# A change to a kernel

A Trainium2 kernel in raw Bass. Each change is traced through the code before it is run; then its result is given, and at the end why.

## The inputs

From the reference program:

~~~python
kernel_name = 'mk_perceiver_d1_seqx_r2_18a80c'
~~~

The reference program's inputs, by name, type and shape:

~~~text
x: float32 [4, 128, 512]
ctx_768: float32 [4, 2048, 384]
L0_xattn_Wq: float32 [512, 512]
L0_xattn_bq: float32 [512]
L0_xattn_Wk: float32 [384, 512]
L0_xattn_bk: float32 [512]
L0_xattn_Wv: float32 [384, 512]
L0_xattn_bv: float32 [512]
L0_attn_W_dq: float32 [512, 128]
L0_attn_W_uq: float32 [128, 512]
L0_attn_q_ln_g: float32 [128]
L0_attn_q_ln_b: float32 [128]
L0_attn_W_dkv: float32 [512, 128]
L0_attn_W_ukv: float32 [128, 1024]
L0_attn_kv_ln_g: float32 [128]
L0_attn_kv_ln_b: float32 [128]
L0_attn_W_o: float32 [512, 512]
L0_ffn_gate_w: float32 [16, 512]
L0_ffn_bias_e: float32 [16]
L0_ffn_up_w: float32 [16, 256, 512]
L0_ffn_down_w: float32 [16, 512, 256]
L0_ffn_shared_up: float32 [1024, 512]
L0_ffn_shared_down: float32 [512, 1024]
~~~

## The kernel

This version passes the check below. Parts that the changes do not touch are left out, as marked.

~~~python
from contextlib import ExitStack
import numpy as np
import concourse.bass as bass
from concourse import mybir
P = 128
F32 = mybir.dt.float32
F32R = mybir.dt.float32r
U8 = mybir.dt.uint8
ALU = mybir.AluOpType
ACT = mybir.ActivationFunctionType
AX = mybir.AxisListType
SHARED_BLOCKS = 4
def layer_program(nc, x, ctx_in, wq, wkT, wv, wd, wu, woT, experts, bq, bk, bv, gate, bias_e,
                  gammas_betas, out):
    NB, S, D = x.shape
    NKEY, TD = ctx_in.shape[1:]
    DC = D // P
    TC = TD // P
    CHUNK = 512
    KT = CHUNK // P
    NCH = NKEY // CHUNK
    G = NB * NCH
    HEADS = 16
    DH = D // HEADS
    ROWS = P // DH
    HT = HEADS // ROWS
    NX = experts.shape[0]
    NE = gate.shape[2]
    NSH = NX - NE
    IC = 2
    HALF = DC * IC * P
    T = NB * S
    GROUPS, PER, TOP_GROUPS, TOP_K, ROUTED_SCALE = 4, 4, 2, 4, 2.5
    EPS = 1e-5
    XSCALE = float(D) ** -0.5
    HSCALE = float(DH) ** -0.5
    RING = 8
    NW = 6
    W_Q, W_K, W_V, W_D, W_U, W_O = range(NW)
    assert S == P and HALF == IC * D and NE == GROUPS * PER and wd.shape[2] == 2 * P
    assert NB == 4 and HT == 4 and ROWS == 4 and NCH == KT == 4 and NSH == SHARED_BLOCKS
    with ExitStack() as es:
        def sb(name, shape, dt=F32):
            return es.enter_context(nc.sbuf_tensor(name, shape, dt))
        def sem(name):
            return es.enter_context(nc.semaphore(name))
        ident = sb("ident", [P, P])
        upper = sb("upper", [P, P])
        lowest = sb("lowest", [P, 1])
# ... lines 50 to 60 left out
        res = sb("res", [P, NB, D])
# ... lines 62 to 64 left out
        raw = sb("raw", [P, 2, 2 * HALF])
        UW = sb("UW", [P, 4 * HALF], F32R)
        DW = sb("DW", [P, 4 * HALF], F32R)
# ... lines 68 to 71 left out
        stats = sb("stats", [P, 3 * NB, 6])
# ... lines 73 to 86 left out
        hmax = sb("hmax", [P, NB, HEADS])
        hnb = sb("hnb", [P, NB, HEADS])
        hden = sb("hden", [P, NB, HEADS])
        hrd = sb("hrd", [P, NB, HEADS])
        wq_h, wq_l = UW[:, 0:2 * HALF], UW[:, 2 * HALF:4 * HALF]
        wk_h, wk_l = DW[:, 0:DC * TD], DW[:, DC * TD:2 * DC * TD]
        c_h = UW[:, 0:2 * T].rearrange("p (g t) -> p g t", g=2)
        c_l = UW[:, 2 * T:4 * T].rearrange("p (g t) -> p g t", g=2)
        oT_h, oT_l = DW[:, 0:TD], DW[:, TD:2 * TD]
        wd_h, wd_l = DW[:, 2 * HALF:3 * HALF], DW[:, 3 * HALF:4 * HALF]
# ... lines 97 to 99 left out
        RING_B, CT_B, QK_B, S_B, WT_B = RING * KT * TD * 4, 4 * TC * CHUNK * 4, 2 * TC * T * 4, 2 * NKEY * 4, 2 * CHUNK * 4
        sb("arena", [P, (RING_B + CT_B + QK_B + S_B + WT_B) // 4])
        ring_at = start
        ct_at = ring_at + RING_B
        qk_at = ct_at + CT_B
        s_at = qk_at + QK_B
        wt_at = s_at + S_B
        def at(name, shape, offset, dt=F32):
            return nc.alloc_sbuf_tensor_at(name, shape, dt, offset=offset)
# ... lines 109 to 117 left out
        wu_w = at("wu_w", [P, 2, 3 * D], qk_at, F32R)
        QT = at("QT", [P, HT, T], ring_at)
        KTr = at("KTr", [P, HT, T], ring_at + 8192)
        V = at("V", [P, NB, D], ring_at + 16384)
        hwT = at("hwT", [P, ROWS, HT * P], ring_at + 24576)
        masked_at = at("masked_at", [P, 2, HT * P], ring_at + 32768, U8)
        aT = at("aT", [P, 2, HT * P], ring_at + 34816, F32R)
        hw = at("hw", [P, 2, ROWS, HT * P], s_at)
# ... lines 126 to 147 left out
        cw_dram = nc.dram_tensor("cw_dram", (NE, T), F32, kind="Internal").ap()
        bank = [es.enter_context(nc.psum_tensor(f"bank{i}", [P, 512], F32)) for i in range(8)]
        x_in, small_in = sem("x_in"), sem("small_in")
# ... lines 151 to 153 left out
        w_hi, w_lo = sem("w_hi"), sem("w_lo")
        u_hi, u_lo, d_hi, d_lo = sem("u_hi"), sem("u_lo"), sem("d_hi"), sem("d_lo")
        var_ok, rstd_ok, xn_ok, xT_mm, xhi_ok, xlo_ok = (sem(n) for n in ("var_ok", "rstd_ok", "xn_ok", "xT_mm", "xhi_ok", "xlo_ok"))
# ... lines 157 to 161 left out
        oT_mm, oThi_ok, oTlo_ok, att_mm, down_mm, var2_ok, rstd2_ok, cqn_ok, cqT_mm, cf_ok, chi_ok, clo_ok = (sem(n) for n in (
            "oT_mm", "oThi_ok", "oTlo_ok", "att_mm", "down_mm", "var2_ok", "rstd2_ok", "cqn_ok", "cqT_mm", "cf_ok", "chi_ok", "clo_ok"))
        qkv_mm, qkv_act, qkv_dve, hs_mm, hnb_ok, exp_ok, hrd_ok, hw_ok, hwT_mm, hwT_ok, a_mm, ahi_ok, alo_ok, wo_mm = (sem(n) for n in (
            "qkv_mm", "qkv_act", "qkv_dve", "hs_mm", "hnb_ok", "exp_ok", "hrd_ok", "hw_ok", "hwT_mm", "hwT_ok", "a_mm", "ahi_ok", "alo_ok", "wo_mm"))
# ... lines 166 to 170 left out
        NSMALL = 7
        PAIRS = (NX - 2 - NSH) // 2
        def tok(b):
            return slice(b * S, (b + 1) * S)
        STEPS = G + 11
        def batch_at(step, first):
            b, r = divmod(step - first, NCH)
            return b if r == 0 and 0 <= b < NB else None
        block = es.enter_context(nc.Block())
        @block.sync
        def _(sp):
            sp.dma_start(res[:, 0:1, :], x[0:1].rearrange("b s d -> s b d")).then_inc(x_in, 16)
            sp.dma_start(raw[:, 0, :], wq[:, :, :].rearrange("p c n -> p (c n)")).then_inc(raw_in[0], 16)
            sp.dma_start(res[:, 1:NB, :], x[1:NB].rearrange("b s d -> s b d")).then_inc(x_in, 16)
            sp.dma_start(raw[:, 1, 0:DC * TD], wkT[:, :, :].rearrange("p c n -> p (c n)")).then_inc(raw_in[1], 16)
            sp.dma_start(bq_s[:], bq).then_inc(small_in, 16)
            sp.dma_start(bk_s[:], bk).then_inc(small_in, 16)
            sp.dma_start(bv_s[:], bv.partition_broadcast(P)).then_inc(small_in, 16)
            sp.dma_start(gate_s[:], gate).then_inc(small_in, 16)
            sp.dma_start(bias_s[:], bias_e.partition_broadcast(P)).then_inc(small_in, 16)
            for i in range(2):
                sp.dma_start(gb_s[:, i, :], gammas_betas[:, i, :]).then_inc(small_in, 16)
            def load_chunk(g):
                b, c = divmod(g, NCH)
                if g >= RING:
                    sp.wait_ge(o_mm, g - RING + 1)
                src = ctx_in[b, c * CHUNK:(c + 1) * CHUNK, :].rearrange("(p k) t -> p k t", k=KT)
                sp.dma_start(ring[:, g % RING], src).then_inc(ctx_at[g % RING], 16)
            def load_item(n, src, cols):
                sp.wait_ge(w_lo, n - 1)
                sp.dma_start(raw[:, n % 2, 0:cols], src.rearrange("p c n -> p (c n)")).then_inc(raw_in[n % 2], 16)
            for g in range(RING):
                load_chunk(g)
                if g == 3:
                    load_item(W_V, wv, TC * D)
                if g == 5:
                    load_item(W_D, wd, DC * 2 * P)
            load_item(W_U, wu, 3 * D)
            load_item(W_O, woT, DC * D)
            for g in range(RING, G):
                load_chunk(g)
            def load_expert(e, parity):
                sp.dma_start(raw[:, parity, :], experts[bass.ds(e, 1)].rearrange("e p n -> p (e n)")).then_inc(raw_in[parity], 16)
            sp.wait_ge(w_lo, NW - 1)
            load_expert(0, 0)
            sp.wait_ge(w_lo, NW)
            load_expert(1, 1)
            def load_next(e, parity):
                sp.wait_ge(u_lo, e + 1)
                sp.wait_ge(d_lo, e + 1)
                load_expert(e + 2, parity)
            for e in range(NSH):
                load_next(e, e % 2)
            sp.wait_ge(cwT_ok, 1)
            sp.dma_start(cw_dram, cwT[:, :]).then_inc(cw_out, 16)
            sp.wait_ge(cw_out, 16)
            for i in range(4):
                k = NE // 4
                sp.dma_start(cwb[:, i * k:(i + 1) * k, :], cw_dram[i * k:(i + 1) * k, :].partition_broadcast(P)).then_inc(cwb_in[i], 16)
            with sp.Fori(0, PAIRS) as i:
                for p in range(2):
                    load_next(i * 2 + NSH + p, p)
            for b in range(NB):
                sp.wait_ge(y_ok, b + 1)
                sp.dma_start(out[b], y[:, b, :]).then_inc(y_out, 16)
            sp.wait_ge(y_out, 16 * NB)
        @block.gpsimd
        def _(pool):
            nc.gpsimd.memset(ident[:], 0.0).then_inc(pool_link, 1)
            nc.gpsimd.memset(upper[:], 0.0).then_inc(pool_link, 1)
            nc.gpsimd.memset(earlier[:], 1.0).then_inc(pool_link, 1)
            nc.gpsimd.memset(lowest[:], -3.4e38).then_inc(consts, 1)
            nc.gpsimd.memset(mhalf[:], -0.5).then_inc(consts, 1)
            pool.wait_ge(pool_link, 3)
            nc.gpsimd.affine_select(out=ident[:], in_=ident[:], compare_op=ALU.not_equal, fill=1.0, base=0,
                                    pattern=[[-1, P]], channel_multiplier=1).then_inc(consts, 1)
            nc.gpsimd.affine_select(out=upper[:], in_=upper[:], compare_op=ALU.is_ge, fill=1.0, base=0,
                                    pattern=[[-1, P]], channel_multiplier=1).then_inc(consts, 1)
            nc.gpsimd.affine_select(out=earlier[:], in_=earlier[:], compare_op=ALU.is_gt, fill=0.0, base=0,
                                    pattern=[[1, NE], [-1, NE]], channel_multiplier=0).then_inc(consts, 1)
            pool.wait_ge(consts, 5)
            def inverse_root(n):
                pool.wait_ge(var_ok, n + 1)
                nc.gpsimd.tensor_tensor(rstd[:, n:n + 1], var[:, n:n + 1], mhalf[:, 0:1], ALU.pow).then_inc(rstd_ok, 1)
            for n in range(NB):
                inverse_root(n)
            for step in range(STEPS):
                if (b := batch_at(step, 11)) is not None:
                    inverse_root(NB + b)
                if (b := batch_at(step, 13)) is not None:
                    pool.wait_ge(var2_ok, b + 1)
                    nc.gpsimd.tensor_tensor(rstd2[:, b, :], var2[:, b, :], mhalf[:, 0:2], ALU.pow).then_inc(rstd2_ok, 1)
            for b in range(NB + 1):
                if b < NB:
                    for r in range(ROWS):
                        pool.wait_ge(hrd_ok, b * ROWS + r + 1)
                        w3 = hw[:, b % 2, r, :].rearrange("p (j k) -> p j k", j=HT)
                        rd = hrd[:, b, r * HT:(r + 1) * HT].unsqueeze(2).to_broadcast([P, HT, P])
                        nc.gpsimd.tensor_tensor(w3, w3, rd, ALU.mult).then_inc(hw_ok, 1)
                if b >= 1:
                    inverse_root(2 * NB + b - 1)
        @block.scalar
        def _(act_e):
            copy = nc.scalar.copy
            def item_hi(n, dst, cols):
                act_e.wait_ge(raw_in[n % 2], 16 * (n // 2 + 1))
                copy(dst, raw[:, n % 2, 0:cols]).then_inc(w_hi, 1)
            def up_hi(pair, p):
                act_e.wait_ge(raw_in[p], (pair + NW // 2 + 1) * 16)
                copy(u_w[p][0], raw[:, p, 0:HALF]).then_inc(u_hi, 1)
            def down_hi(e, p):
                copy(d_w[p][0], raw[:, p, HALF:2 * HALF]).then_inc(d_hi, 1)
            def rows_hi(n, src):
                act_e.wait_ge(xT_mm, n + 1)
                copy(xT_h[:, :, tok(n % NB)], src[:, :].rearrange("p (c t) -> p c t", c=DC)).then_inc(xhi_ok, 1)
# ... lines 286 to 297 left out
            for step in range(STEPS):
# ... lines 299 to 309 left out
                if step == 19:
                    act_e.wait_ge(s_mm, G)
                    item_hi(W_U, wu_w[:, 0, :], 3 * D)
                if step == 21:
                    item_hi(W_O, wo_w[:, 0, :], DC * D)
                if (b := batch_at(step, 14)) is not None:
                    act_e.wait_ge(cf_ok, b + 1)
                    copy(c_h[:, :, tok(b)], cf[:, :, :]).then_inc(chi_ok, 1)
                if (b := batch_at(step, 12)) is not None:
                    rows_hi(NB + b, bank[7])
# ... lines 320 to 326 left out
                if 0 <= g < G:
                    act_e.wait_ge(wT_mm, g + 1)
                    if g >= 2:
                        act_e.wait_ge(o_mm, g - 1)
                    copy(wT[:, g % 2, :], bank[5][:]).then_inc(wT_ok, 1)
                if (b := batch_at(step, 10)) is not None:
                    act_e.wait_ge(oT_mm, b + 1)
                    copy(oT_h, bank[7][:, 0:TD]).then_inc(oThi_ok, 1)
            def qkv_dst(n):
                return QT[:, n, :] if n < HT else KTr[:, n - HT, :] if n < 2 * HT else V[:, n - 2 * HT, :]
            for n in range(0, 2 * HT + NB, 2):
                act_e.wait_ge(qkv_mm, n + 1)
                copy(qkv_dst(n), bank[n % 6][:]).then_inc(qkv_act, 1)
            for b in range(NB + 2):
                for r in range(ROWS):
                    if b < NB:
                        act_e.wait_ge(hnb_ok, b * ROWS + r + 1)
                        for j in range(HT):
                            i = r * HT + j
                            e = nc.scalar.activation(hw[:, b % 2, r, j * P:(j + 1) * P], bank[r][:, j * P:(j + 1) * P],
                                                     ACT.Exp, bias=hnb[:, b, i:i + 1], scale=HSCALE,
                                                     accum_out=hden[:, b, i:i + 1])
                        e.then_inc(exp_ok, 1)
                    if 1 <= b <= NB:
                        act_e.wait_ge(hwT_mm, (b - 1) * ROWS + r + 1)
                        copy(hwT[:, r, :], bank[4 + r % 2][:]).then_inc(hwT_ok, 1)
                if b >= 2:
                    rows_hi(2 * NB + b - 2, bank[7])
                if 1 <= b <= NB:
                    act_e.wait_ge(a_mm, b)
                    copy(aT[:, 0, :], bank[6][:]).then_inc(ahi_ok, 1)
                if b in (2, 3):
                    up_hi(0, b % 2)
                    down_hi(b - 2, b % 2)
            act_e.wait_ge(lg_mm, 1)
            nc.scalar.activation(r_exp[:].rearrange("p b e -> p (b e)"), bank[0][:, 0:NB * NE], ACT.Exp, scale=-1.0).then_inc(rexp_ok, 1)
            def squares(e, p):
                for m in range(IC):
                    act_e.wait_ge(up_mm, IC * e + m + 1)
                    nc.scalar.activation(act[:, p, m, :], bank[4 + IC * p + m][:], ACT.Relu).then_inc(relu_ok, 1)
                    act_e.wait_ge(relu_ok, IC * e + m + 1)
                    nc.scalar.activation(act[:, p, m, :], act[:, p, m, :], ACT.Square).then_inc(sq_ok, 1)
# ... lines 369 to 386 left out
        def _(dve):
            V_ = nc.vector
            links = [0]
            def link(ins):
                links[0] += 1
                ins.then_inc(dve_link, 1)
                dve.wait_ge(dve_link, links[0])
            def f32(ap):
                return ap.bitcast(F32)
            def item_lo(n, hi, lo, cols):
                dve.wait_ge(w_hi, n + 1)
                V_.tensor_tensor(lo, raw[:, n % 2, 0:cols], f32(hi), ALU.subtract).then_inc(w_lo, 1)
            def up_lo(e, p):
                dve.wait_ge(u_hi, e + 1)
                V_.tensor_tensor(u_w[p][1], raw[:, p, 0:HALF], f32(u_w[p][0]), ALU.subtract).then_inc(u_lo, 1)
            def down_lo(e, p):
                dve.wait_ge(d_hi, e + 1)
                V_.tensor_tensor(d_w[p][1], raw[:, p, HALF:2 * HALF], f32(d_w[p][0]), ALU.subtract).then_inc(d_lo, 1)
            def norm(n):
                b = n % NB
                link(V_.bn_stats(stats[:, n, :], res[:, b, :]))
                link(V_.bn_aggr(mv[:, n, :], stats[:, n, :]))
                V_.tensor_scalar(var[:, n:n + 1], mv[:, n, 1:2], EPS, None, ALU.add).then_inc(var_ok, 1)
                if n >= 2:
                    dve.wait_ge(xT_mm, n - 1)
                dve.wait_ge(rstd_ok, n + 1)
                V_.tensor_scalar(xn[:, n % 2, :], res[:, b, :], mv[:, n, 0:1], rstd[:, n:n + 1],
                                 ALU.subtract, ALU.mult).then_inc(xn_ok, 1)
            def rows_lo(n, src):
                dve.wait_ge(xhi_ok, n + 1)
                V_.tensor_tensor(xT_l[:, :, tok(n % NB)], src[:, :].rearrange("p (c t) -> p c t", c=DC),
                                 f32(xT_h[:, :, tok(n % NB)]), ALU.subtract).then_inc(xlo_ok, 1)
            dve.wait_ge(x_in, 32)
            for b in range(NB):
                norm(b)
# ... lines 422 to 442 left out
            for step in range(STEPS):
# ... lines 444 to 453 left out
                if step == 19:
                    item_lo(W_U, wu_w[:, 0, :], wu_w[:, 1, :], 3 * D)
                if step == 21:
                    item_lo(W_O, wo_w[:, 0, :], wo_w[:, 1, :], DC * D)
                if (b := batch_at(step, 14)) is not None:
# ... lines 459 to 501 left out
                if (b := batch_at(step, 10)) is not None:
                    dve.wait_ge(oThi_ok, b + 1)
                    V_.tensor_tensor(oT_l, bank[7][:, 0:TD], f32(oT_h), ALU.subtract).then_inc(oTlo_ok, 1)
            def qkv_dst(n):
                return QT[:, n, :] if n < HT else KTr[:, n - HT, :] if n < 2 * HT else V[:, n - 2 * HT, :]
            for n in range(1, 2 * HT + NB, 2):
                dve.wait_ge(qkv_mm, n + 1)
                V_.tensor_copy(qkv_dst(n), bank[n % 6][:]).then_inc(qkv_dve, 1)
            def mask_and_max(b, r):
                i = b * ROWS + r
                s3 = bank[r][:].rearrange("p (j k) -> p j k", j=HT)
                out3 = masked_at[:, i % 2, :].rearrange("p (j k) -> p j k", j=HT)
                dve.wait_ge(hs_mm, i + 1)
                link(V_.scalar_tensor_tensor(out=out3, in0=s3, scalar=0.0, in1=upper[:].unsqueeze(1).to_broadcast([P, HT, P]),
                                             op0=ALU.is_equal, op1=ALU.max))
                link(V_.copy_predicated(bank[r][:], masked_at[:, i % 2, :], lowest[:, 0:1].to_broadcast([P, HT * P])))
                link(V_.tensor_reduce(out=hmax[:, b, r * HT:(r + 1) * HT], in_=s3, op=ALU.max, axis=AX.X))
                V_.tensor_scalar(hnb[:, b, r * HT:(r + 1) * HT], hmax[:, b, r * HT:(r + 1) * HT], -HSCALE, None,
                                 ALU.mult).then_inc(hnb_ok, 1)
            def inverse_sums(b, r):
                dve.wait_ge(exp_ok, b * ROWS + r + 1)
                V_.reciprocal(hrd[:, b, r * HT:(r + 1) * HT], hden[:, b, r * HT:(r + 1) * HT]).then_inc(hrd_ok, 1)
            for b in range(NB + 2):
                if b < NB:
                    mask_and_max(b, 0)
                    for r in range(1, ROWS):
                        mask_and_max(b, r)
                        inverse_sums(b, r - 1)
                    inverse_sums(b, ROWS - 1)
                if b >= 2:
                    rows_lo(2 * NB + b - 2, bank[7])
                if 1 <= b <= NB:
                    dve.wait_ge(ahi_ok, b)
                    V_.tensor_tensor(aT[:, 1, :], bank[6][:], f32(aT[:, 0, :]), ALU.subtract).then_inc(alo_ok, 1)
                    dve.wait_ge(wo_mm, b)
                    link(V_.tensor_tensor(res[:, b - 1, :], bank[7][:], res[:, b - 1, :], ALU.add))
                    norm(2 * NB + b - 1)
                if b in (2, 3):
                    up_lo(b - 2, b % 2)
                    down_lo(b - 2, b % 2)
            def flat(t):
                return t[:].rearrange("p b e -> p (b e)")
            def ranks(dst, c1, c2, v, n):
                mine = v[:].unsqueeze(3).to_broadcast([P, NB, n, n])
                other = v[:].unsqueeze(2).to_broadcast([P, NB, n, n])
                V_.tensor_tensor(c1[:], other, mine, ALU.is_gt)
                link(V_.tensor_tensor(c2[:], other, mine, ALU.is_equal))
                link(V_.tensor_tensor(c2[:], c2[:], earlier[:, 0:n, 0:n].unsqueeze(1).to_broadcast([P, NB, n, n]), ALU.mult))
                link(V_.tensor_tensor(c1[:], c1[:], c2[:], ALU.add))
                link(V_.tensor_reduce(out=dst[:], in_=c1[:], op=ALU.add, axis=AX.X))
# ... lines 552 to 573 left out
            def gated(e, p, routed):
                for m in range(IC):
                    k = IC * e + m + 1
                    dve.wait_ge(sq_ok, k)
                    a = act[:, p, m, :]
                    if routed:
                        V_.tensor_tensor(a, a, cwb[:, bass.ds(e - NSH, 1), :].rearrange("p e t -> p (e t)"), ALU.mult).then_inc(weighted, 1)
                        dve.wait_ge(weighted, k - IC * NSH)
                    V_.tensor_copy(gh[:, p, m, :], a).then_inc(ghi_ok, 1)
                    dve.wait_ge(ghi_ok, k)
                    V_.tensor_tensor(gl[:, p, m, :], a, f32(gh[:, p, m, :]), ALU.subtract).then_inc(g_ok, 1)
# ... lines 585 to 613 left out
        def _(pe):
            mm = nc.tensor.matmul
            def split_mm(dst, a, b, start, stop):
                mm(dst, a[0], b[1], start=start, stop=False)
                mm(dst, a[0], b[0], start=False, stop=False)
                return mm(dst, a[1], b[0], start=False, stop=stop)
            def rows_T(n, dst):
                pe.wait_ge(xn_ok, n + 1)
                for c in range(DC):
                    last = nc.tensor.transpose(dst[:, c * P:(c + 1) * P], xn[:, n % 2, c * P:(c + 1) * P], ident[:])
                last.then_inc(xT_mm, 1)
# ... lines 625 to 722 left out
            pe.wait_ge(clo_ok, NB)
            pe.wait_ge(w_lo, W_U + 1)
            for n in range(2 * HT + NB):
                if n >= 6:
                    pe.wait_ge(qkv_dve if n % 2 else qkv_act, (n - 6) // 2 + 1)
                if n < 2 * HT:
                    i, o = n // HT, n * P
                    last = split_mm(bank[n % 6][:], (wu_w[:, 0, o:o + P], wu_w[:, 1, o:o + P]), (c_h[:, i, :], c_l[:, i, :]), True, True)
                else:
                    b = n - 2 * HT
                    last = split_mm(bank[n % 6][:], (c_h[:, 1, tok(b)], c_l[:, 1, tok(b)]),
                                    (wu_w[:, 0, 2 * D:3 * D], wu_w[:, 1, 2 * D:3 * D]), True, True)
                last.then_inc(qkv_mm, 1)
            pe.wait_ge(qkv_act, HT + NB // 2)
            pe.wait_ge(qkv_dve, HT + NB // 2)
            def attend(b, r):
                pe.wait_ge(hwT_ok, b * ROWS + r + 1)
                if r == 0 and b >= 1:
                    pe.wait_ge(alo_ok, b)
                rows = slice(r * DH, (r + 1) * DH)
                for j in range(HT):
                    h = j * ROWS + r
                    last = mm(bank[6][rows, j * P:(j + 1) * P], V[:, b, h * DH:(h + 1) * DH], hwT[:, r, j * P:(j + 1) * P],
                              start=True, stop=True)
                return last
            for b in range(NB + 2):
                if b < NB:
                    for r in range(ROWS):
                        rows = slice(r * DH, (r + 1) * DH)
                        if b >= 1:
                            pe.wait_ge(exp_ok, (b - 1) * ROWS + r + 1)
                        for j in range(HT):
                            last = mm(bank[r][:, j * P:(j + 1) * P], QT[rows, j, tok(b)], KTr[rows, j, tok(b)], start=True, stop=True)
                        last.then_inc(hs_mm, 1)
                if b >= 2:
                    rows_T(2 * NB + b - 2, bank[7])
                if 1 <= b <= NB:
                    a = b - 1
                    for r in range(ROWS):
                        i = a * ROWS + r
                        pe.wait_ge(hw_ok, i + 1)
                        if i >= 2:
                            pe.wait_ge(hwT_ok, i - 1)
                        for j in range(HT):
                            last = nc.tensor.transpose(bank[4 + r % 2][:, j * P:(j + 1) * P], hw[:, a % 2, r, j * P:(j + 1) * P], ident[:])
                        last.then_inc(hwT_mm, 1)
                        if r >= 1:
                            attend(a, r - 1)
                    attend(a, ROWS - 1).then_inc(a_mm, 1)
                    pe.wait_ge(w_lo, W_O + 1)
                    pe.wait_ge(alo_ok, a + 1)
                    if a >= 1:
                        pe.wait_ge(xlo_ok, 2 * NB + a)
                    for j in range(HT):
                        last = split_mm(bank[7][:], (aT[:, 0, j * P:(j + 1) * P], aT[:, 1, j * P:(j + 1) * P]),
                                        (wo_w[:, 0, j * D:(j + 1) * D], wo_w[:, 1, j * D:(j + 1) * D]), j == 0, j == HT - 1)
                    last.then_inc(wo_mm, 1)
            pe.wait_ge(xlo_ok, 3 * NB)
            for b in range(NB):
# ... lines 782 to 785 left out
            def up(e, p, first=False):
                pe.wait_ge(u_lo, e + 1)
                for m in range(IC):
                    if not first:
                        pe.wait_ge(relu_ok, IC * (e - 2) + m + 1)
                    for c in range(DC):
                        o = c * IC * P + m * P
                        last = split_mm(bank[4 + IC * p + m][:], (u_w[p][0][:, o:o + P], u_w[p][1][:, o:o + P]),
                                        (xT_h[:, c, :], xT_l[:, c, :]), c == 0, c == DC - 1)
                    last.then_inc(up_mm, 1)
# ... lines 796 to 832 left out
def kernel(**inputs):
# ... lines 834 to 836 left out
    D = a["x"].shape[2]
    def rows(w):
        return w.reshape(-1, P, w.shape[1]).transpose(1, 0, 2)
# ... lines 840 to 868 left out
    aps = [nc.dram_tensor(f"in_{k}", v.shape, mybir.dt.from_np(v.dtype), kind="ExternalInput").ap() for k, v in arrays.items()]
    out = nc.dram_tensor("out_y", a["x"].shape, F32, kind="ExternalOutput").ap()
# ... lines 871 to 874 left out
~~~

## The check

Each version is built for the chip and then run in the instruction-level simulator with its race detector on. The run must end, and the outputs must be finite and agree with the reference within bounds. A version can fail by a data race, a semaphore race, a deadlock, NaN or inf, wrong values, a read of memory that it has not written, or a refusal by the build. The simulator fills memory that was never written with NaN and refuses most reads of bytes that still belong to an earlier tile. The race detector takes semaphore waits and drains, with what follows from them, as order. Queue order serves between TensorE's matmuls and transposes, except in the row-tile case below; on another engine it does not order a compute instruction's write after an earlier compute instruction's read, whatever the distance. It also counts as data races, when nothing orders them, two engines on one PSUM bank and 32-partition quadrant, reads included; two matmuls from different row tiles of one tiling mode into one bank and quadrant; and two Pool instructions in which different Q7 cores both read or both write the same 16 partitions, the cores being counted from each operand's start partition. A wait on an engine's compute instruction covers its earlier compute instructions. Most reads of SBUF or PSUM bytes last written under another tensor's name are refused, padding included.

## Change 1, to the kernel above

~~~diff
--- before.py
+++ after.py
@@ -93,6 +93,8 @@
         c_h = UW[:, 0:2 * T].rearrange("p (g t) -> p g t", g=2)
         c_l = UW[:, 2 * T:4 * T].rearrange("p (g t) -> p g t", g=2)
         oT_h, oT_l = DW[:, 0:TD], DW[:, TD:2 * TD]
+        wuq = [DW[:, 2 * TD + i * D:2 * TD + (i + 1) * D] for i in range(2)]
+        wukv = [UW[:, 2 * HALF + i * 2 * D:2 * HALF + (i + 1) * 2 * D] for i in range(2)]
         wd_h, wd_l = DW[:, 2 * HALF:3 * HALF], DW[:, 3 * HALF:4 * HALF]
         u_w = [[UW[:, (2 * p + i) * HALF:(2 * p + i + 1) * HALF] for i in range(2)] for p in range(2)]
         d_w = [[DW[:, (2 * p + i) * HALF:(2 * p + i + 1) * HALF] for i in range(2)] for p in range(2)]
@@ -115,14 +117,11 @@
         sc = at("sc", [P, 2, NKEY], s_at)
         wT = at("wT", [P, 2, CHUNK], wt_at)
         wo_w = at("wo_w", [P, 2, DC * D], ct_at, F32R)
-        wu_w = at("wu_w", [P, 2, 3 * D], qk_at, F32R)
-        QT = at("QT", [P, HT, T], ring_at)
-        KTr = at("KTr", [P, HT, T], ring_at + 8192)
-        V = at("V", [P, NB, D], ring_at + 16384)
-        hwT = at("hwT", [P, ROWS, HT * P], ring_at + 24576)
-        masked_at = at("masked_at", [P, 2, HT * P], ring_at + 32768, U8)
-        aT = at("aT", [P, 2, HT * P], ring_at + 34816, F32R)
-        hw = at("hw", [P, 2, ROWS, HT * P], s_at)
+        qkv = at("qkv", [P, 2, 3, D], ring_at)
+        hwT = at("hwT", [P, 2, HT * P], qk_at)
+        aT = at("aT", [P, 2, HT * P], qk_at + 4096, F32R)
+        masked_at = at("masked_at", [P, 2, HT * P], qk_at + 8192, U8)
+        hw = at("hw", [P, ROWS, HT * P], s_at)
         cwb = at("cwb", [P, NE, T], ring_at)
         act = at("act", [P, 2, IC, T], ring_at + 32768)
         gh = at("gh", [P, 2, IC, T], ct_at, F32R)
@@ -147,7 +146,7 @@
         r_c2 = at("r_c2", [P, NB, NE, NE], s_at + 4096)
         cw_dram = nc.dram_tensor("cw_dram", (NE, T), F32, kind="Internal").ap()
         bank = [es.enter_context(nc.psum_tensor(f"bank{i}", [P, 512], F32)) for i in range(8)]
-        x_in, small_in = sem("x_in"), sem("small_in")
+        x_in, small_in = [sem(f"x_in{b}") for b in range(NB)], sem("small_in")
         raw_in = [sem("raw_in0"), sem("raw_in1")]
         ctx_at = [sem(f"ctx_in{i}") for i in range(RING)]
         consts = sem("consts")
@@ -161,8 +160,8 @@
             "cT_mm", "cThi_ok", "cTlo_ok", "s_mm", "s_ok", "xnb_ok", "w_ok", "wT_mm", "wT_ok", "o_mm", "o_ok"))
         oT_mm, oThi_ok, oTlo_ok, att_mm, down_mm, var2_ok, rstd2_ok, cqn_ok, cqT_mm, cf_ok, chi_ok, clo_ok = (sem(n) for n in (
             "oT_mm", "oThi_ok", "oTlo_ok", "att_mm", "down_mm", "var2_ok", "rstd2_ok", "cqn_ok", "cqT_mm", "cf_ok", "chi_ok", "clo_ok"))
-        qkv_mm, qkv_act, qkv_dve, hs_mm, hnb_ok, exp_ok, hrd_ok, hw_ok, hwT_mm, hwT_ok, a_mm, ahi_ok, alo_ok, wo_mm = (sem(n) for n in (
-            "qkv_mm", "qkv_act", "qkv_dve", "hs_mm", "hnb_ok", "exp_ok", "hrd_ok", "hw_ok", "hwT_mm", "hwT_ok", "a_mm", "ahi_ok", "alo_ok", "wo_mm"))
+        qkv_mm, qkv_ok, hs_mm, hnb_ok, exp_ok, hrd_ok, hw_ok, hwT_mm, hwT_ok, a_mm, ahi_ok, alo_ok, wo_mm = (sem(n) for n in (
+            "qkv_mm", "qkv_ok", "hs_mm", "hnb_ok", "exp_ok", "hrd_ok", "hw_ok", "hwT_mm", "hwT_ok", "a_mm", "ahi_ok", "alo_ok", "wo_mm"))
         lg_mm, rexp_ok, cw_ok, cwT_mm, cwT_ok, cw_out = (sem(n) for n in ("lg_mm", "rexp_ok", "cw_ok", "cwT_mm", "cwT_ok", "cw_out"))
         cwb_in = [sem(f"cwb_in{i}") for i in range(4)]
         up_mm, relu_ok, sq_ok, g_ok, acc_mm, y_mm, y_ok, y_out = (sem(n) for n in (
@@ -172,16 +171,27 @@
         PAIRS = (NX - 2 - NSH) // 2
         def tok(b):
             return slice(b * S, (b + 1) * S)
-        STEPS = G + 11
+        Q_STEP = G
+        U_STEP = Q_STEP + 2
+        UNITS = NB * ROWS
+        STEPS = U_STEP + UNITS + 5
         def batch_at(step, first):
             b, r = divmod(step - first, NCH)
             return b if r == 0 and 0 <= b < NB else None
+        def unit_at(step, lag):
+            u = step - U_STEP - lag
+            return u if 0 <= u < UNITS else None
+        def experts_first(step, up, down):
+            if step >= STEPS - 4:
+                e, half = divmod(step - (STEPS - 4), 2)
+                (down if half else up)(e)
+        WO_STEP = U_STEP + ROWS - 1 + 4
         block = es.enter_context(nc.Block())
         @block.sync
         def _(sp):
-            sp.dma_start(res[:, 0:1, :], x[0:1].rearrange("b s d -> s b d")).then_inc(x_in, 16)
+            for b in range(NB):
+                sp.dma_start(res[:, b, :], x[b]).then_inc(x_in[b], 16)
             sp.dma_start(raw[:, 0, :], wq[:, :, :].rearrange("p c n -> p (c n)")).then_inc(raw_in[0], 16)
-            sp.dma_start(res[:, 1:NB, :], x[1:NB].rearrange("b s d -> s b d")).then_inc(x_in, 16)
             sp.dma_start(raw[:, 1, 0:DC * TD], wkT[:, :, :].rearrange("p c n -> p (c n)")).then_inc(raw_in[1], 16)
             sp.dma_start(bq_s[:], bq).then_inc(small_in, 16)
             sp.dma_start(bk_s[:], bk).then_inc(small_in, 16)
@@ -260,20 +270,21 @@
                 if (b := batch_at(step, 13)) is not None:
                     pool.wait_ge(var2_ok, b + 1)
                     nc.gpsimd.tensor_tensor(rstd2[:, b, :], var2[:, b, :], mhalf[:, 0:2], ALU.pow).then_inc(rstd2_ok, 1)
-            for b in range(NB + 1):
-                if b < NB:
-                    for r in range(ROWS):
-                        pool.wait_ge(hrd_ok, b * ROWS + r + 1)
-                        w3 = hw[:, b % 2, r, :].rearrange("p (j k) -> p j k", j=HT)
-                        rd = hrd[:, b, r * HT:(r + 1) * HT].unsqueeze(2).to_broadcast([P, HT, P])
-                        nc.gpsimd.tensor_tensor(w3, w3, rd, ALU.mult).then_inc(hw_ok, 1)
-                if b >= 1:
-                    inverse_root(2 * NB + b - 1)
+                if (u := unit_at(step, 0)) is not None:
+                    b, r = divmod(u, ROWS)
+                    pool.wait_ge(hrd_ok, u + 1)
+                    w3 = hw[:, r, :].rearrange("p (j k) -> p j k", j=HT)
+                    rd = hrd[:, b, r * HT:(r + 1) * HT].unsqueeze(2).to_broadcast([P, HT, P])
+                    nc.gpsimd.tensor_tensor(w3, w3, rd, ALU.mult).then_inc(hw_ok, 1)
+                if (b := batch_at(step, WO_STEP)) is not None:
+                    inverse_root(2 * NB + b)
         @block.scalar
         def _(act_e):
             copy = nc.scalar.copy
             def item_hi(n, dst, cols):
                 act_e.wait_ge(raw_in[n % 2], 16 * (n // 2 + 1))
+                if n == W_U:
+                    copy(wukv[0], raw[:, n % 2, D:3 * D])
                 copy(dst, raw[:, n % 2, 0:cols]).then_inc(w_hi, 1)
             def up_hi(pair, p):
                 act_e.wait_ge(raw_in[p], (pair + NW // 2 + 1) * 16)
@@ -307,11 +318,12 @@
                     item_hi(W_V, wv_w[:, 0, :], TC * D)
                 if step == 2:
                     item_hi(W_D, wd_h, HALF)
-                if step == 19:
+                if step == 4:
+                    item_hi(W_U, wuq[0], D)
+                if step == G + 1:
                     act_e.wait_ge(s_mm, G)
-                    item_hi(W_U, wu_w[:, 0, :], 3 * D)
-                if step == 21:
                     item_hi(W_O, wo_w[:, 0, :], DC * D)
+                experts_first(step, lambda e: up_hi(0, e), lambda e: down_hi(e, e))
                 if (b := batch_at(step, 14)) is not None:
                     act_e.wait_ge(cf_ok, b + 1)
                     copy(c_h[:, :, tok(b)], cf[:, :, :]).then_inc(chi_ok, 1)
@@ -332,32 +344,31 @@
                 if (b := batch_at(step, 10)) is not None:
                     act_e.wait_ge(oT_mm, b + 1)
                     copy(oT_h, bank[7][:, 0:TD]).then_inc(oThi_ok, 1)
-            def qkv_dst(n):
-                return QT[:, n, :] if n < HT else KTr[:, n - HT, :] if n < 2 * HT else V[:, n - 2 * HT, :]
-            for n in range(0, 2 * HT + NB, 2):
-                act_e.wait_ge(qkv_mm, n + 1)
-                copy(qkv_dst(n), bank[n % 6][:]).then_inc(qkv_act, 1)
-            for b in range(NB + 2):
-                for r in range(ROWS):
-                    if b < NB:
-                        act_e.wait_ge(hnb_ok, b * ROWS + r + 1)
-                        for j in range(HT):
-                            i = r * HT + j
-                            e = nc.scalar.activation(hw[:, b % 2, r, j * P:(j + 1) * P], bank[r][:, j * P:(j + 1) * P],
-                                                     ACT.Exp, bias=hnb[:, b, i:i + 1], scale=HSCALE,
-                                                     accum_out=hden[:, b, i:i + 1])
-                        e.then_inc(exp_ok, 1)
-                    if 1 <= b <= NB:
-                        act_e.wait_ge(hwT_mm, (b - 1) * ROWS + r + 1)
-                        copy(hwT[:, r, :], bank[4 + r % 2][:]).then_inc(hwT_ok, 1)
-                if b >= 2:
-                    rows_hi(2 * NB + b - 2, bank[7])
-                if 1 <= b <= NB:
-                    act_e.wait_ge(a_mm, b)
-                    copy(aT[:, 0, :], bank[6][:]).then_inc(ahi_ok, 1)
-                if b in (2, 3):
-                    up_hi(0, b % 2)
-                    down_hi(b - 2, b % 2)
+                for i in range(3):
+                    if (b := batch_at(step, Q_STEP + i)) is not None:
+                        act_e.wait_ge(qkv_mm, 3 * b + i + 1)
+                        copy(qkv[:, b % 2, i, :], bank[2][:]).then_inc(qkv_ok, 1)
+                if (u := unit_at(step, 2)) is not None:
+                    act_e.wait_ge(hwT_mm, u + 1)
+                    if u >= 2:
+                        act_e.wait_ge(a_mm, u - 1)
+                    copy(hwT[:, u % 2, :], bank[3][:]).then_inc(hwT_ok, 1)
+                if (u := unit_at(step, 0)) is not None:
+                    b, r = divmod(u, ROWS)
+                    act_e.wait_ge(hnb_ok, u + 1)
+                    if u >= ROWS:
+                        act_e.wait_ge(hwT_mm, u - ROWS + 1)
+                    for j in range(HT):
+                        i = r * HT + j
+                        e = nc.scalar.activation(hw[:, r, j * P:(j + 1) * P], bank[u % 2][:, j * P:(j + 1) * P],
+                                                 ACT.Exp, bias=hnb[:, b, i:i + 1], scale=HSCALE,
+                                                 accum_out=hden[:, b, i:i + 1])
+                    e.then_inc(exp_ok, 1)
+                if (b := batch_at(step, WO_STEP)) is not None:
+                    act_e.wait_ge(a_mm, ROWS * (b + 1))
+                    copy(aT[:, 0, :], bank[4][:]).then_inc(ahi_ok, 1)
+                if (b := batch_at(step, WO_STEP + 1)) is not None:
+                    rows_hi(2 * NB + b, bank[6])
             act_e.wait_ge(lg_mm, 1)
             nc.scalar.activation(r_exp[:].rearrange("p b e -> p (b e)"), bank[0][:, 0:NB * NE], ACT.Exp, scale=-1.0).then_inc(rexp_ok, 1)
             def squares(e, p):
@@ -395,6 +406,8 @@
                 return ap.bitcast(F32)
             def item_lo(n, hi, lo, cols):
                 dve.wait_ge(w_hi, n + 1)
+                if n == W_U:
+                    V_.tensor_tensor(wukv[1], raw[:, n % 2, D:3 * D], f32(wukv[0]), ALU.subtract)
                 V_.tensor_tensor(lo, raw[:, n % 2, 0:cols], f32(hi), ALU.subtract).then_inc(w_lo, 1)
             def up_lo(e, p):
                 dve.wait_ge(u_hi, e + 1)
@@ -402,23 +415,44 @@
             def down_lo(e, p):
                 dve.wait_ge(d_hi, e + 1)
                 V_.tensor_tensor(d_w[p][1], raw[:, p, HALF:2 * HALF], f32(d_w[p][0]), ALU.subtract).then_inc(d_lo, 1)
-            def norm(n):
-                b = n % NB
-                link(V_.bn_stats(stats[:, n, :], res[:, b, :]))
+            def moments(n):
+                link(V_.bn_stats(stats[:, n, :], res[:, n % NB, :]))
                 link(V_.bn_aggr(mv[:, n, :], stats[:, n, :]))
                 V_.tensor_scalar(var[:, n:n + 1], mv[:, n, 1:2], EPS, None, ALU.add).then_inc(var_ok, 1)
+            def normalise(n):
+                b = n % NB
                 if n >= 2:
                     dve.wait_ge(xT_mm, n - 1)
                 dve.wait_ge(rstd_ok, n + 1)
                 V_.tensor_scalar(xn[:, n % 2, :], res[:, b, :], mv[:, n, 0:1], rstd[:, n:n + 1],
                                  ALU.subtract, ALU.mult).then_inc(xn_ok, 1)
+            def norm(n):
+                moments(n)
+                normalise(n)
             def rows_lo(n, src):
                 dve.wait_ge(xhi_ok, n + 1)
                 V_.tensor_tensor(xT_l[:, :, tok(n % NB)], src[:, :].rearrange("p (c t) -> p c t", c=DC),
                                  f32(xT_h[:, :, tok(n % NB)]), ALU.subtract).then_inc(xlo_ok, 1)
-            dve.wait_ge(x_in, 32)
-            for b in range(NB):
-                norm(b)
+            def mask_and_max(u):
+                b, r = divmod(u, ROWS)
+                s3 = bank[u % 2][:].rearrange("p (j k) -> p j k", j=HT)
+                out3 = masked_at[:, u % 2, :].rearrange("p (j k) -> p j k", j=HT)
+                dve.wait_ge(hs_mm, u + 1)
+                link(V_.scalar_tensor_tensor(out=out3, in0=s3, scalar=0.0, in1=upper[:].unsqueeze(1).to_broadcast([P, HT, P]),
+                                             op0=ALU.is_equal, op1=ALU.max))
+                link(V_.copy_predicated(bank[u % 2][:], masked_at[:, u % 2, :], lowest[:, 0:1].to_broadcast([P, HT * P])))
+                link(V_.tensor_reduce(out=hmax[:, b, r * HT:(r + 1) * HT], in_=s3, op=ALU.max, axis=AX.X))
+                V_.tensor_scalar(hnb[:, b, r * HT:(r + 1) * HT], hmax[:, b, r * HT:(r + 1) * HT], -HSCALE, None,
+                                 ALU.mult).then_inc(hnb_ok, 1)
+            def inverse_sums(u):
+                b, r = divmod(u, ROWS)
+                dve.wait_ge(exp_ok, u + 1)
+                V_.reciprocal(hrd[:, b, r * HT:(r + 1) * HT], hden[:, b, r * HT:(r + 1) * HT]).then_inc(hrd_ok, 1)
+            for b in range(NB):
+                dve.wait_ge(x_in[b], 16)
+                moments(b)
+            for b in range(NB):
+                normalise(b)
             item_lo(W_Q, wq_h, wq_l, 2 * HALF)
             item_lo(W_K, wk_h, wk_l, DC * TD)
             for b in range(NB):
@@ -451,10 +485,11 @@
                     item_lo(W_V, wv_w[:, 0, :], wv_w[:, 1, :], TC * D)
                 if step == 2:
                     item_lo(W_D, wd_h, wd_l, HALF)
-                if step == 19:
-                    item_lo(W_U, wu_w[:, 0, :], wu_w[:, 1, :], 3 * D)
-                if step == 21:
+                if step == 4:
+                    item_lo(W_U, wuq[0], wuq[1], D)
+                if step == G + 1:
                     item_lo(W_O, wo_w[:, 0, :], wo_w[:, 1, :], DC * D)
+                experts_first(step, lambda e: up_lo(e, e), lambda e: down_lo(e, e))
                 if (b := batch_at(step, 14)) is not None:
                     dve.wait_ge(cqT_mm, b + 1)
                     for i in range(2):
@@ -502,43 +537,18 @@
                 if (b := batch_at(step, 10)) is not None:
                     dve.wait_ge(oThi_ok, b + 1)
                     V_.tensor_tensor(oT_l, bank[7][:, 0:TD], f32(oT_h), ALU.subtract).then_inc(oTlo_ok, 1)
-            def qkv_dst(n):
-                return QT[:, n, :] if n < HT else KTr[:, n - HT, :] if n < 2 * HT else V[:, n - 2 * HT, :]
-            for n in range(1, 2 * HT + NB, 2):
-                dve.wait_ge(qkv_mm, n + 1)
-                V_.tensor_copy(qkv_dst(n), bank[n % 6][:]).then_inc(qkv_dve, 1)
-            def mask_and_max(b, r):
-                i = b * ROWS + r
-                s3 = bank[r][:].rearrange("p (j k) -> p j k", j=HT)
-                out3 = masked_at[:, i % 2, :].rearrange("p (j k) -> p j k", j=HT)
-                dve.wait_ge(hs_mm, i + 1)
-                link(V_.scalar_tensor_tensor(out=out3, in0=s3, scalar=0.0, in1=upper[:].unsqueeze(1).to_broadcast([P, HT, P]),
-                                             op0=ALU.is_equal, op1=ALU.max))
-                link(V_.copy_predicated(bank[r][:], masked_at[:, i % 2, :], lowest[:, 0:1].to_broadcast([P, HT * P])))
-                link(V_.tensor_reduce(out=hmax[:, b, r * HT:(r + 1) * HT], in_=s3, op=ALU.max, axis=AX.X))
-                V_.tensor_scalar(hnb[:, b, r * HT:(r + 1) * HT], hmax[:, b, r * HT:(r + 1) * HT], -HSCALE, None,
-                                 ALU.mult).then_inc(hnb_ok, 1)
-            def inverse_sums(b, r):
-                dve.wait_ge(exp_ok, b * ROWS + r + 1)
-                V_.reciprocal(hrd[:, b, r * HT:(r + 1) * HT], hden[:, b, r * HT:(r + 1) * HT]).then_inc(hrd_ok, 1)
-            for b in range(NB + 2):
-                if b < NB:
-                    mask_and_max(b, 0)
-                    for r in range(1, ROWS):
-                        mask_and_max(b, r)
-                        inverse_sums(b, r - 1)
-                    inverse_sums(b, ROWS - 1)
-                if b >= 2:
-                    rows_lo(2 * NB + b - 2, bank[7])
-                if 1 <= b <= NB:
-                    dve.wait_ge(ahi_ok, b)
-                    V_.tensor_tensor(aT[:, 1, :], bank[6][:], f32(aT[:, 0, :]), ALU.subtract).then_inc(alo_ok, 1)
-                    dve.wait_ge(wo_mm, b)
-                    link(V_.tensor_tensor(res[:, b - 1, :], bank[7][:], res[:, b - 1, :], ALU.add))
-                    norm(2 * NB + b - 1)
-                if b in (2, 3):
-                    up_lo(b - 2, b % 2)
-                    down_lo(b - 2, b % 2)
+                if (u := unit_at(step, 0)) is not None:
+                    mask_and_max(u)
+                if (u := unit_at(step, 0)) is not None:
+                    inverse_sums(u)
+                if (b := batch_at(step, WO_STEP)) is not None:
+                    dve.wait_ge(ahi_ok, b + 1)
+                    V_.tensor_tensor(aT[:, 1, :], bank[4][:], f32(aT[:, 0, :]), ALU.subtract).then_inc(alo_ok, 1)
+                    dve.wait_ge(wo_mm, b + 1)
+                    link(V_.tensor_tensor(res[:, b, :], bank[5][:], res[:, b, :], ALU.add))
+                    norm(2 * NB + b)
+                if (b := batch_at(step, WO_STEP + 1)) is not None:
+                    rows_lo(2 * NB + b, bank[6])
             def flat(t):
                 return t[:].rearrange("p b e -> p (b e)")
             def ranks(dst, c1, c2, v, n):
@@ -720,63 +730,60 @@
                     for t in range(TC):
                         last = nc.tensor.transpose(bank[7][:, t * P:(t + 1) * P], onorm[:, t * P:(t + 1) * P], ident[:])
                     last.then_inc(oT_mm, 1)
-            pe.wait_ge(clo_ok, NB)
-            pe.wait_ge(w_lo, W_U + 1)
-            for n in range(2 * HT + NB):
-                if n >= 6:
-                    pe.wait_ge(qkv_dve if n % 2 else qkv_act, (n - 6) // 2 + 1)
-                if n < 2 * HT:
-                    i, o = n // HT, n * P
-                    last = split_mm(bank[n % 6][:], (wu_w[:, 0, o:o + P], wu_w[:, 1, o:o + P]), (c_h[:, i, :], c_l[:, i, :]), True, True)
-                else:
-                    b = n - 2 * HT
-                    last = split_mm(bank[n % 6][:], (c_h[:, 1, tok(b)], c_l[:, 1, tok(b)]),
-                                    (wu_w[:, 0, 2 * D:3 * D], wu_w[:, 1, 2 * D:3 * D]), True, True)
-                last.then_inc(qkv_mm, 1)
-            pe.wait_ge(qkv_act, HT + NB // 2)
-            pe.wait_ge(qkv_dve, HT + NB // 2)
-            def attend(b, r):
-                pe.wait_ge(hwT_ok, b * ROWS + r + 1)
-                if r == 0 and b >= 1:
-                    pe.wait_ge(alo_ok, b)
-                rows = slice(r * DH, (r + 1) * DH)
-                for j in range(HT):
-                    h = j * ROWS + r
-                    last = mm(bank[6][rows, j * P:(j + 1) * P], V[:, b, h * DH:(h + 1) * DH], hwT[:, r, j * P:(j + 1) * P],
-                              start=True, stop=True)
-                return last
-            for b in range(NB + 2):
-                if b < NB:
-                    for r in range(ROWS):
-                        rows = slice(r * DH, (r + 1) * DH)
-                        if b >= 1:
-                            pe.wait_ge(exp_ok, (b - 1) * ROWS + r + 1)
-                        for j in range(HT):
-                            last = mm(bank[r][:, j * P:(j + 1) * P], QT[rows, j, tok(b)], KTr[rows, j, tok(b)], start=True, stop=True)
-                        last.then_inc(hs_mm, 1)
-                if b >= 2:
-                    rows_T(2 * NB + b - 2, bank[7])
-                if 1 <= b <= NB:
-                    a = b - 1
-                    for r in range(ROWS):
-                        i = a * ROWS + r
-                        pe.wait_ge(hw_ok, i + 1)
-                        if i >= 2:
-                            pe.wait_ge(hwT_ok, i - 1)
-                        for j in range(HT):
-                            last = nc.tensor.transpose(bank[4 + r % 2][:, j * P:(j + 1) * P], hw[:, a % 2, r, j * P:(j + 1) * P], ident[:])
-                        last.then_inc(hwT_mm, 1)
-                        if r >= 1:
-                            attend(a, r - 1)
-                    attend(a, ROWS - 1).then_inc(a_mm, 1)
+                for i in range(3):
+                    if (b := batch_at(step, Q_STEP + i)) is None:
+                        continue
+                    pe.wait_ge(clo_ok, b + 1)
+                    pe.wait_ge(w_lo, W_U + 1)
+                    if b + i > 0:
+                        pe.wait_ge(qkv_ok, 3 * b + i)
+                    for j in range(HT):
+                        if i == 2:
+                            last = split_mm(bank[2][:], (c_h[:, 1, tok(b)], c_l[:, 1, tok(b)]),
+                                            (wukv[0][:, D:2 * D], wukv[1][:, D:2 * D]), True, True)
+                            break
+                        w = (wuq, wukv)[i]
+                        last = split_mm(bank[2][:, j * P:(j + 1) * P], (w[0][:, j * P:(j + 1) * P], w[1][:, j * P:(j + 1) * P]),
+                                        (c_h[:, i, tok(b)], c_l[:, i, tok(b)]), True, True)
+                    last.then_inc(qkv_mm, 1)
+                if (u := unit_at(step, 0)) is not None:
+                    b, r = divmod(u, ROWS)
+                    rows = slice(r * DH, (r + 1) * DH)
+                    pe.wait_ge(qkv_ok, 3 * b + 2)
+                    if u >= 2:
+                        pe.wait_ge(exp_ok, u - 1)
+                    for j in range(HT):
+                        o = slice(j * P, (j + 1) * P)
+                        last = mm(bank[u % 2][:, o], qkv[rows, b % 2, 0, o], qkv[rows, b % 2, 1, o], start=True, stop=True)
+                    last.then_inc(hs_mm, 1)
+                if (u := unit_at(step, 3)) is not None:
+                    b, r = divmod(u, ROWS)
+                    rows = slice(r * DH, (r + 1) * DH)
+                    pe.wait_ge(hwT_ok, u + 1)
+                    pe.wait_ge(qkv_ok, 3 * b + 3)
+                    if r == 0 and b >= 1:
+                        pe.wait_ge(alo_ok, b)
+                    for j in range(HT):
+                        h = j * ROWS + r
+                        last = mm(bank[4][rows, j * P:(j + 1) * P], qkv[:, b % 2, 2, h * DH:(h + 1) * DH],
+                                  hwT[:, u % 2, j * P:(j + 1) * P], start=True, stop=True)
+                    last.then_inc(a_mm, 1)
+                if (u := unit_at(step, 2)) is not None:
+                    pe.wait_ge(hw_ok, u + 1)
+                    if u >= 1:
+                        pe.wait_ge(hwT_ok, u)
+                    for j in range(HT):
+                        last = nc.tensor.transpose(bank[3][:, j * P:(j + 1) * P], hw[:, u % ROWS, j * P:(j + 1) * P], ident[:])
+                    last.then_inc(hwT_mm, 1)
+                if (b := batch_at(step, WO_STEP)) is not None:
                     pe.wait_ge(w_lo, W_O + 1)
-                    pe.wait_ge(alo_ok, a + 1)
-                    if a >= 1:
-                        pe.wait_ge(xlo_ok, 2 * NB + a)
+                    pe.wait_ge(alo_ok, b + 1)
                     for j in range(HT):
-                        last = split_mm(bank[7][:], (aT[:, 0, j * P:(j + 1) * P], aT[:, 1, j * P:(j + 1) * P]),
+                        last = split_mm(bank[5][:], (aT[:, 0, j * P:(j + 1) * P], aT[:, 1, j * P:(j + 1) * P]),
                                         (wo_w[:, 0, j * D:(j + 1) * D], wo_w[:, 1, j * D:(j + 1) * D]), j == 0, j == HT - 1)
                     last.then_inc(wo_mm, 1)
+                if (b := batch_at(step, WO_STEP + 1)) is not None:
+                    rows_T(2 * NB + b, bank[6])
             pe.wait_ge(xlo_ok, 3 * NB)
             for b in range(NB):
                 for c in range(DC):
~~~

### Trace

1. The hunks in order.
 - Views: `wuq` in `DW[:, 2*TD:...]`, `wukv` in `UW[:, 2*HALF:...]`.
 - Arena: `wu_w`, `QT`, `KTr`, `V` go; `qkv` at `ring_at`; `hwT`, `aT`, `masked_at` at `qk_at`; `hw` loses one buffer at `s_at`.
 - Semaphores: `x_in` becomes four; `qkv_act`/`qkv_dve` become `qkv_ok`.
 - Schedule: `Q_STEP`, `U_STEP`, `UNITS`, `WO_STEP`, a longer `STEPS`, `unit_at`, `experts_first`.
 - SP: one x load per batch.
 - Pool, ACT, DVE, PE: the self-attention phase moves into the step loop, with banks 0/1 for scores, 2 for qkv, 3 for hwT, 4 for attention, 5 for the output projection, 6 for transposed rows.

2. Constants. HEADS=16, HT=ROWS=4 and P=128 give DH=32, D=512, DC=4, T=512, HALF=1024. NCH=4, NB=4 give G=16. So Q_STEP=16, U_STEP=18, UNITS=16, STEPS=39, WO_STEP=18+3+4=25. A view is tested first: `c_h`/`c_l` fill UW columns 0 to 2047 and `wukv` fills 2048 to 4095, so they are disjoint. `wuq` starts at 2*TD, behind `oT_l`. The bound `raw[:, 1, 0:DC * TD]` gives TD<=512, so `wuq` ends at or below 2048, where `wd_h` starts. Columns q, k, v of `raw` are 0:D, D:2D, 2D:3D, and the matmuls pick wuq, wukv[0:D], wukv[D:2D]. These agree with the old offsets.

3. Does `w_hi` cover the extra copy into `wukv[0]`? The increment sits on the later copy of the same engine, and a wait covers earlier instructions; the DVE pair is covered by `w_lo` likewise. `load_expert(0, 0)` waits for `w_lo` 5, so `raw[:, 0]` is released properly.

4. x loads: each `x_in[b]` gets one increment of 16, and `moments(b)` waits for 16. The Trainium skill says only the full 16 means the data landed, and with one DMA per semaphore no mixing exists. `normalise` reads `rstd` after `rstd_ok`. This closes.

5. qkv buffer. For b=2, `qkv[:, 0, 0, :]` is rewritten by ACT at step 24 after `qkv_mm` 7. PE had issued the scores of units 0 to 3 at steps 18 to 21, so the wait covers them. V of b=2 is written at step 26 after `qkv_mm` 9; attention units 0 to 3 ran on PE at steps 21 to 24. Both orders hold. Bank 2 is refilled only after `pe.wait_ge(qkv_ok, 3 * b + i)`.

6. Scores and `hw`. Unit u uses bank u%2, and PE waits `exp_ok` u-1, which is exp of unit u-2. ACT rewrites `hw[:, r]` after `hwT_mm` u-3, the transpose of unit u-4. The Pool multiply precedes that transpose through `hw_ok`. These close. The last readers of the old arena and bank contents (`sc`, the context ring, the context banks) stand partly in left-out lines and are not guessed at.

7. First trips of the interleave.
 - Step 18: PE scores u=0 wait `qkv_ok` 2; DVE masks, ACT exps, DVE inverts, Pool scales. No engine waits on a later item.
 - Step 20: PE transposes u=0, needing `hw_ok` 1; ACT copies hwT after `hwT_mm` 1.
 - Step 21: PE attends u=0 (`hwT_ok` 1), then transposes u=1; ACT copies u=1.
 - Step 24: PE attends u=3, so `a_mm` reaches 4, then transposes u=4, so `hwT_mm` reaches 5. ACT copies u=4, so `hwT_ok` reaches 5.

8. A middle trip, step 25, is the first at which the batch boundary and `WO_STEP` meet. On PE, `unit_at(step, 3)` gives u=25-18-3=4, so b=1, r=0. The lines are `pe.wait_ge(hwT_ok, u + 1)` (5, met), `pe.wait_ge(qkv_ok, 3 * b + 3)` (6, met by step 22), and `if r == 0 and b >= 1: pe.wait_ge(alo_ok, b)`, which needs `alo_ok` 1. Only after this block does PE reach `unit_at(step, 2)`, u=5, whose transposes take `hwT_mm` to 6.

9. Who gives `alo_ok` 1? DVE, in `if (b := batch_at(step, WO_STEP))`; batch_at(25, 25) is b=0, so this happens in step 25, not before. DVE first waits `ahi_ok` 1. ACT gives `ahi_ok` in its own step-25 `WO_STEP` block, which is the penultimate block of the trip.

10. Can ACT reach that block? Its step-25 order is the qkv copy (K of b=2, `qkv_mm` 8, issued by PE ahead of the attend block, so met), then `unit_at(step, 2)`: u=5, `act_e.wait_ge(hwT_mm, u + 1)`, so `hwT_mm` 6. Step 7 leaves the count at 5 after step 24, and the sixth comes from PE's transposes behind the `alo_ok` wait of step 8.

11. Is there another way out? `alo_ok` has one producer and `hwT_mm` one. Each queue takes its instructions in program order; the Trainium skill states that ACT is strict FIFO and that PE's matmuls stay in program order, with only weight loads pulled ahead. So PE waits for `alo_ok` 1, DVE for `ahi_ok` 1, ACT for `hwT_mm` 6, and `hwT_mm` 6 waits behind PE's stalled attend. The cycle does not depend on timing.

12. Remaining places. `experts_first` begins at step 35: up_hi(0,0) needs `raw_in[0]` 64 (W_Q, W_V, W_U, expert 0), which matches. The overwritten `c_h` was last read by `qkv_mm` 12, which ACT awaits at step 30. `aT` of batch b is rewritten after `a_mm` 4(b+1), later on PE than the previous projection. None of these is reached after step 25.

13. Weighing: the printed order and reuse checks before step 25 close; some context-pipeline bank uses are left out. The wait cycle at step 25 is met on every schedule, with all its lines printed. The forecast is a hang at the first batch boundary of the attention units.

Verdict before the run: it deadlocks (chance of passing: 3 in 100).

### Result

The version deadlocked.

~~~text
DeadlockException: Deadlock detected!
simulate(): machine quiescent with 39 timeline(s) still parked — deadlock:
  core 0 I-1285: parked on SemWait { wait: SyncWait { sync_type: semaphore, id: 164, ant_name: Some("exp_ok"), wait_mode: sem_ge_imm, wait_value: Some(8), wait_reg: None }, receive_overhead_ns: 7 }
  core 0 I-138: parked on SemWait { wait: SyncWait { sync_type: semaphore, id: 119, ant_name: Some("u_lo"), wait_mode: sem_ge_imm, wait_value: Some(1), wait_reg: None }, receive_overhead_ns: 0 }
  core 0 I-249: parked on SemWait { wait: SyncWait { sync_type: semaphore, id: 165, ant_name: Some("hrd_ok"), wait_mode: sem_ge_imm, wait_value: Some(8), wait_reg: None }, receive_overhead_ns: 35 }
[cut]
~~~

## Trying a fix

Steps 8 to 10 found this cycle. In the cut message, DVE's `exp_ok` 8 and Pool's `hrd_ok` 8 are unit 7, step 25: ACT's exp stands behind its `hwT_mm` 6 wait. PE must issue unit 5's transposes before its `alo_ok` 1 wait; moving that block leaves bank 4 guarded.

~~~diff
--- before.py
+++ after.py
@@ -757,4 +757,11 @@
                         last = mm(bank[u % 2][:, o], qkv[rows, b % 2, 0, o], qkv[rows, b % 2, 1, o], start=True, stop=True)
                     last.then_inc(hs_mm, 1)
+                if (u := unit_at(step, 2)) is not None:
+                    pe.wait_ge(hw_ok, u + 1)
+                    if u >= 1:
+                        pe.wait_ge(hwT_ok, u)
+                    for j in range(HT):
+                        last = nc.tensor.transpose(bank[3][:, j * P:(j + 1) * P], hw[:, u % ROWS, j * P:(j + 1) * P], ident[:])
+                    last.then_inc(hwT_mm, 1)
                 if (u := unit_at(step, 3)) is not None:
                     b, r = divmod(u, ROWS)
@@ -769,11 +776,4 @@
                                   hwT[:, u % 2, j * P:(j + 1) * P], start=True, stop=True)
                     last.then_inc(a_mm, 1)
-                if (u := unit_at(step, 2)) is not None:
-                    pe.wait_ge(hw_ok, u + 1)
-                    if u >= 1:
-                        pe.wait_ge(hwT_ok, u)
-                    for j in range(HT):
-                        last = nc.tensor.transpose(bank[3][:, j * P:(j + 1) * P], hw[:, u % ROWS, j * P:(j + 1) * P], ident[:])
-                    last.then_inc(hwT_mm, 1)
                 if (b := batch_at(step, WO_STEP)) is not None:
                     pe.wait_ge(w_lo, W_O + 1)
~~~

At step 25 `hwT_mm` reaches 6 from `hw_ok` 6 and `hwT_ok` 5, both given before. ACT then copies unit 5 with `a_mm` 4 met, does exp 7 and gives `ahi_ok` 1; DVE gives `alo_ok` 1 and PE attends unit 4. Steps 29 and 33 repeat this. The counts and `hwT` halves still fit. The risk is a bank or arena overlap with left-out context lines, hidden so far by the hang. Chance of passing: 80 in 100.

The patched version passed the check.

The pass confirms that the moved transposes break the cycle; the patched version was not run on a chip. At step 25 they depend on neither `ahi_ok` 1 nor `alo_ok` 1. The patch cures the fault and keeps the interleave. It gives up issuing each attend ahead of the next unit's `hw_ok` wait. Above the patch, "Steps 8 to 10 found this cycle" is too much: they found its PE and ACT waits, but not DVE's wait for `exp_ok` 8. The "PE must issue" there is false too: `WO_STEP` one step earlier, at 24 with `a_mm` 4, is another cure by the code, untested.

## Why change 1 failed

A wait in a shared trip has to be fed by a block that its producer reaches without needing anything behind that wait. The rule comes from the code's waits and the skill pages' in-order queues; a chip would hang too.

In the old kernel PE had already waited for `alo_ok` at `a + 1` at the end of the trip, before the next batch's transposes and `attend`, and the ACT and DVE blocks that fed this wait needed only work that PE had issued ahead of it.

The trace in hindsight. Step 8 with step 10 decided it. Step 11 places DVE wrongly. "DVE for `ahi_ok` 1" is false, and step 9's "DVE first waits `ahi_ok` 1" holds only inside the `WO_STEP` block: at step 25 DVE first runs `mask_and_max(7)` and `inverse_sums(7)`, and parks there. The engines would park in the loop the trace gave only in another block order, for example DVE's `WO_STEP` block ahead of its unit blocks, though the hang itself is certain. Both loops pass through ACT's wait for PE's transposes, so one move on PE opens both. The bank and arena uses set aside in steps 6 and 13 rested on left-out lines; the patched version raised no fault there, on the simulator.

To carry over. When a phase is software-pipelined into shared steps, take the first trip where a new batch's unit meets the previous batch's finish, and list each engine's blocks in program order. Every wait must be fed by a block that its producer reaches without needing anything that the waiter issues only after that wait.
